# A change to a kernel

A Trainium2 kernel in Tile for eight cores. Each change is traced through the code before it is run; then its result is given, and at the end why.

## The inputs

From the reference program:

~~~python
kernel_name = 'mk_perceiver_d1_seqx_r2_32679e'
~~~

The reference program's inputs, by name, type and shape, before any split over the cores:

~~~text
x: bfloat16 [8, 128, 512]
ctx_1024: bfloat16 [8, 2048, 512]
L0_xattn_wq: bfloat16 [512, 512]
L0_xattn_bq: bfloat16 [512]
L0_xattn_wk: bfloat16 [512, 512]
L0_xattn_bk: bfloat16 [512]
L0_xattn_wv: bfloat16 [512, 512]
L0_xattn_bv: bfloat16 [512]
L0_xattn_wo: bfloat16 [512, 512]
L0_xattn_bo: bfloat16 [512]
L0_attn_Wq: bfloat16 [1024, 512]
L0_attn_Wk: bfloat16 [1024, 512]
L0_attn_Wv: bfloat16 [1024, 512]
L0_attn_Wo: bfloat16 [512, 1024]
L0_attn_lq1: bfloat16 [16, 32]
L0_attn_lk1: bfloat16 [16, 32]
L0_attn_lq2: bfloat16 [16, 32]
L0_attn_lk2: bfloat16 [16, 32]
L0_attn_rms_scale: bfloat16 [64]
L0_ffn_gate_w: bfloat16 [512, 8]
L0_ffn_gate_b: bfloat16 [8]
L0_ffn_expert_w: bfloat16 [8, 512, 512]
L0_ffn_expert_b: bfloat16 [8, 512]
~~~

## The kernel

This version passes the check below.

~~~python
from concourse import mybir
import concourse.bass as bass
from concourse.masks import make_identity
FP = mybir.dt.float32
BF = mybir.dt.bfloat16
AF = mybir.ActivationFunctionType
ALU = mybir.AluOpType
AX = mybir.AxisListType
ET = mybir.EngineType
CORES = ("core_a", "core_b", "hbm")
def input_shard_spec():
    return {"x": (CORES, None, None), "ctx_1024": (CORES, None, None)}
def kernel(tc, ins, outs):
    nc = tc.nc
    with tc.tile_pool(name="sb", bufs=1) as sb, tc.tile_pool(name="rot", bufs=2) as rot, \
            tc.tile_pool(name="ps", bufs=1, space=bass.MemoryType.PSUM) as ps:
        with tc.manual_schedule(engines={ET.PE, ET.DVE, ET.Activation, ET.Pool}):
            fin = compute(tc, nc, ins, sb, rot, ps)
        every = sb.tile([128, 2, 8, 256], BF, name="every", tag="PT2")
        with tc.collective(replica_groups=[list(range(8))], shared_outs=[every[:]], sems=2) as cc:
            for i in range(2):
                cc.remote_dma_broadcast_einops(every[:, i], fin[i][:], remote_sem=cc.sems[i], repeat="R p f -> S p R f")
            for i in range(2):
                cc.wait_inc(cc.sems[i], 16, acquire=[every[:, i]])
                nc.sync.dma_start(out=outs[0][:, :, i * 256:(i + 1) * 256].rearrange("r p f -> p r f"), in_=every[:, i])
def compute(tc, nc, ins, sb, rot, ps):
    x_d = ins["x"][0]
    ctx_d = ins["ctx_1024"][0]
    D, NCH = 512, 4
    SC = 32.0 ** -0.5
    V_, A_, G_, mm = nc.vector, nc.scalar, nc.gpsimd, nc.tensor.matmul
    def wtile(shape=(128, 512), dt=FP):
        return ps.tile(list(shape), dt, name="w", tag="w", bufs=2)
    def stile(shape=(128, 512), dt=FP):
        return ps.tile(list(shape), dt, name="s", tag="s", bufs=5)
    def otile(shape=(128, 512), dt=FP):
        return ps.tile(list(shape), dt, name="o", tag="o", bufs=1)
    def hslice(i):
        return slice(i * 256, (i + 1) * 256)
    def load_T(name, src, pieces=1):
        rows, cols = src.shape
        t = sb.tile([128, cols // 128, rows], BF, name=name, tag=name)
        r = rows // pieces
        for i in range(pieces):
            nc.sync.dma_start_transpose(out=t[:, :, i * r:(i + 1) * r], in_=src[i * r:(i + 1) * r, :])
        return t
    zz = sb.tile([128, 512], BF, name="zz")
    V_.memset(zz[:], 0.0)
    x_sb = sb.tile([128, D], BF, name="x_sb")
    A_.dma_start(out=x_sb[:], in_=x_d)
    A_.preload_act_table_set("natural_log_exp_and_others")
    bqk = sb.tile([128, 2, 4], BF, name="bqk")
    wk_d = ins["L0_xattn_wk"]
    wkT = sb.tile([128, 4, 512], BF, name="wkT")
    nc.sync.dma_start_transpose(out=wkT[:, :, 0:256], in_=wk_d[0:256, :])
    cT = [load_T("cT0", ctx_d[0:512, :])]
    with nc.allow_non_contiguous_dma(reason="small bias"):
        nc.sync.dma_start(out=bqk[:, 1], in_=ins["L0_xattn_bk"].rearrange("(m p) -> p m", p=128))
        nc.sync.dma_start_transpose(out=wkT[:, :, 256:512], in_=wk_d[256:512, :])
        wvT = load_T("wvT", ins["L0_xattn_wv"][:, :])
        wqT = load_T("wqT", ins["L0_xattn_wq"][:, :])
        nc.sync.dma_start(out=bqk[:, 0], in_=ins["L0_xattn_bq"].rearrange("(m p) -> p m", p=128))
    for c in range(1, NCH):
        cT.append(load_T(f"cT{c}", ctx_d[c * 512:(c + 1) * 512, :]))
    woT = load_T("woT", ins["L0_xattn_wo"][:, :])
    aqT = load_T("aqT", ins["L0_attn_Wq"][:, :])
    akT = load_T("akT", ins["L0_attn_Wk"][:, :])
    avT = load_T("avT", ins["L0_attn_Wv"][:, :])
    aoT = load_T("aoT", ins["L0_attn_Wo"][:, :])
    ident = sb.tile([128, 128], BF, name="ident")
    make_identity(nc, ident[:])
    V = [sb.tile([128, 16, 33], BF, name=f"V{i}") for i in range(16)]
    for i in range(16):
        G_.memset(V[i][:, :, 32:33], 1.0)
    maskn = sb.tile([128, 4, 128], BF, name="maskn")
    G_.memset(maskn[:], 0.0)
    G_.affine_select(out=maskn[:], in_=maskn[:], pattern=[[0, 4], [1, 128]], compare_op=ALU.is_ge,
                     fill=-1e30, base=0, channel_multiplier=-1)
    maskf = maskn[:].rearrange("p a b -> p (a b)")
    bo_r = sb.tile([1, D], BF, name="bo_r")
    G_.dma_start(out=bo_r[:], in_=ins["L0_xattn_bo"].rearrange("(o d) -> o d", o=1))
    bv_bc = sb.tile([128, D], BF, name="bv_bc")
    G_.dma_start(out=bv_bc[:], in_=ins["L0_xattn_bv"].rearrange("(o d) -> o d", o=1).broadcast_to([128, D]))
    lq = []
    for n in ("lq1", "lk1", "lq2", "lk2"):
        t = sb.tile([1, 16, 32], BF, name=n)
        G_.dma_start(out=t[:], in_=ins["L0_attn_" + n].rearrange("(o h) d -> o h d", o=1))
        lq.append(t)
    identn = sb.tile([128, 128], BF, name="identn")
    G_.tensor_scalar(identn[:], ident[:], -1.0, None, op0=ALU.mult)
    gb_bc = sb.tile([128, 8], BF, name="gb_bc")
    G_.dma_start(out=gb_bc[:], in_=ins["L0_ffn_gate_b"].rearrange("(o d) -> o d", o=1).broadcast_to([128, 8]))
    onesq = sb.tile([128, 128], BF, name="onesq")
    G_.memset(onesq[:], 1.0)
    gw = sb.tile([128, 4, 8], BF, name="gw")
    G_.dma_start(out=gw[:], in_=ins["L0_ffn_gate_w"].rearrange("(k p) e -> p k e", p=128))
    eb = sb.tile([128, D], BF, name="eb")
    G_.memset(eb[:], 0.0)
    wbp = sb.tile([128, 128], BF, name="wbp")
    G_.memset(wbp[:], 0.0)
    wT = sb.tile([128, 128], BF, name="wT")
    G_.dma_start(out=eb[0:8], in_=ins["L0_ffn_expert_b"][:, :])
    rs = sb.tile([128, 1], BF, name="rs")
    for i in range(2):
        G_.dma_start(out=rs[i * 64:(i + 1) * 64], in_=ins["L0_attn_rms_scale"].rearrange("(p o) -> p o", o=1))
    pr = []
    for a, b in ((0, 1), (2, 3)):
        t = sb.tile([1, 16, 32], FP, name="pr", tag=("aq", "ak")[a // 2])
        G_.tensor_tensor(out=t[:], in0=lq[a][:], in1=lq[b][:], op=ALU.mult)
        pr.append(t)
    eps = sb.tile([128, 1], FP, name="eps")
    V_.memset(eps[:], 1e-5)
    ones1 = sb.tile([1, 128], FP, name="ones1")
    V_.memset(ones1[:], 1.0)
    ones1b = sb.tile([1, 128], BF, name="ones1b")
    V_.memset(ones1b[:], 1.0)
    onec = sb.tile([128, 1], BF, name="onec")
    V_.memset(onec[:], 1.0)
    def warm(s, n):
        for _ in range(n):
            mm(s[:], lhsT=zz[:, 0:128], rhs=zz[:], start=True, stop=False, skip_group_check=True)
    def fill_mask(s):
        mm(s[:], lhsT=ident[:], rhs=maskf, start=True, stop=False, skip_group_check=True)
    def ln_mean_var(parts, name):
        st = sb.tile([128, len(parts), 6], FP, name=name + "st")
        mv = sb.tile([128, 2], FP, name=name + "mv")
        for i, p in enumerate(parts):
            V_.bn_stats(out=st[:, i], in_=p)
        V_.bn_aggr(out=mv[:], in_=st[:])
        return mv
    def ln_rstd(mv, name):
        rstd = sb.tile([128, 1], FP, name=name + "rs")
        A_.activation(rstd[:], mv[:, 1:2], AF.Ln, bias=eps[:], scale=1.0)
        A_.activation(rstd[:], rstd[:], AF.Exp, scale=-0.5)
        return rstd
    def ln_stats(parts, name):
        mv = ln_mean_var(parts, name)
        return mv, ln_rstd(mv, name)
    def ln_apply(parts, mv, rstd, name):
        h = sb.tile([128, 512], BF, name=name + "h", tag="lnh")
        hT = sb.tile([128, 4, 128], BF, name=name + "hT", tag="lnhT")
        xc = sb.tile([128, 256], FP, name=name + "xc", tag="lnxc")
        nmr = sb.tile([128, 1], FP, name=name + "nmr")
        V_.tensor_scalar(xc[:], parts[0], mv[:, 0:1], None, op0=ALU.subtract)
        V_.scalar_tensor_tensor(out=nmr[:], in0=mv[:, 0:1], scalar=-1.0, in1=rstd[:], op0=ALU.mult, op1=ALU.mult)
        V_.tensor_scalar(h[:, hslice(0)], xc[:], rstd[:], None, op0=ALU.mult)
        A_.activation(h[:, hslice(1)], parts[1], AF.Identity, bias=nmr[:], scale=rstd[:])
        return h, hT
    def ln_apply_T(parts, mv, rstd, name):
        h, hT = ln_apply(parts, mv, rstd, name)
        for i in range(2):
            h_transpose(h, hT, i)
        return hT
    def h_transpose(h, hT, i):
        p = (otile, stile)[i]((128, 2, 128), BF)
        for k in range(2):
            kk = i * 2 + k
            nc.tensor.transpose(p[:, k], h[:, kk * 128:(kk + 1) * 128], ident[:])
        V_.tensor_copy(hT[:, 2 * i:2 * i + 2], p[:])
    warm(stile(), 9)
    qT = sb.tile([128, 4, 128], BF, name="qT")
    KT = sb.tile([128, 4, 4, 512], BF, name="KT")
    PTc = [sb.tile([128, 16, 4, 128], BF, name=f"PT{c}", tag=f"PT{c}") for c in range(NCH)]
    bqkf = sb.tile([128, 2, 4], FP, name="bqkf")
    def K_mm(g):
        c, m = divmod(g, 4)
        kp = stile() if g < 2 else wtile()
        for k in range(4):
            mm(kp[:], lhsT=wkT[:, k, m * 128:(m + 1) * 128], rhs=cT[c][:, k], start=(k == 0), stop=(k == 3))
        return kp
    def K_unit(g):
        c, m = divmod(g, 4)
        kp = K_mm(g)
        if g < 4:
            A_.activation(KT[:, m, c], kp[:], AF.Identity, bias=bqkf[:, 1, m:m + 1])
        else:
            V_.tensor_scalar(KT[:, m, c], kp[:], bqkf[:, 1, m:m + 1], None, op0=ALU.add)
    def V_unit(kt):
        c, t = divmod(kt, 4)
        vp = wtile()
        for k in range(4):
            mm(vp[:], lhsT=cT[c][:, k, t * 128:(t + 1) * 128], rhs=wvT[:, k], start=(k == 0), stop=(k == 3))
        V_.tensor_tensor(out=V[kt][:, :, 0:32], in0=vp[:].rearrange("p (h d) -> p h d", d=32),
                         in1=bv_bc[:].rearrange("p (h d) -> p h d", d=32), op=ALU.add)
    def S_batch(g):
        c, m = divmod(g, 4)
        s = [stile() for _ in range(4)]
        for t in range(4):
            for j in range(4):
                r = slice(32 * j, 32 * j + 32)
                mm(s[j][:, t * 128:(t + 1) * 128], lhsT=KT[r, m, c, t * 128:(t + 1) * 128],
                   rhs=qT[r, m], start=True, stop=True)
        for j in range(4):
            A_.activation(PTc[c][:, m * 4 + j], s[j][:].rearrange("p (a b) -> p a b", b=128), AF.Exp, scale=SC)
    O = [None, None]
    okf = sb.tile([128, 64], BF, name="okf")
    okv = sb.tile([128, 64], FP, name="okv")
    okc = sb.tile([128, 64], FP, name="okc")
    rl = okv[:, 0:16].unsqueeze(2)
    def clamp(a, b):
        G_.tensor_scalar(okc[:, a:b], okv[:, a:b], 2.0 ** -60, 2.0 ** 60, op0=ALU.max, op1=ALU.min)
    def PV_unit(kt, g=0, heads=range(8)):
        c, t = divmod(kt, 4)
        if O[g] is None:
            O[g] = (otile, stile)[g]()
        for hh in heads:
            h = g * 8 + hh
            mm(O[g][:, hh * 33:(hh + 1) * 33], lhsT=PTc[c][:, h, t], rhs=V[kt][:, h],
               start=(kt == 0 and hh == 0), stop=(kt == 15), skip_group_check=True)
    mv, rstd = ln_stats([x_sb[:]], "ln1")
    h1, h1T = ln_apply([x_sb[:, hslice(0)], x_sb[:, hslice(1)]], mv, rstd, "ln1")
    V_.tensor_copy(bqkf[:, 1], bqk[:, 1])
    K_unit(0)
    K_unit(1)
    for i in range(2):
        h_transpose(h1, h1T, i)
    K_unit(2)
    K_unit(3)
    V_unit(0)
    V_unit(1)
    V_.tensor_copy(bqkf[:, 0], bqk[:, 0])
    qp = stile((128, 4, 128))
    for m in range(4):
        for k in range(4):
            mm(qp[:, m], lhsT=wqT[:, k, m * 128:(m + 1) * 128], rhs=h1T[:, k], start=(k == 0), stop=(k == 3))
    V_.tensor_tensor(out=qT[:], in0=qp[:], in1=bqkf[:, 0].unsqueeze(2).broadcast_to([128, 4, 128]), op=ALU.add)
    V_unit(2)
    plan = ["V3 K4", "V4 K5", "V5 K6", "V6 K7", "V7 K8", "V8 K9", "K10 P0 P1 P2", "K11 V9", "K12 V10", "K13 V11",
            "K14 P3 P4 P5", "K15 V12", "V13 P6 P7 P8", "V14 P9 P10 P11", "V15 P12 P13", "P14 P15"]
    for g in range(16):
        S_batch(g)
        for u in plan[g].split():
            {"K": K_unit, "V": V_unit, "P": PV_unit}[u[0]](int(u[1:]))
        if g == 6:
            sm = [sb.tile([1, 16], FP, name=f"sm{i}") for i in range(2)]
            ex = [sb.tile([1, 16], FP, name=f"ex{i}") for i in range(2)]
            V_.reduce_sum(out=sm[0][:], in_=pr[0][:], axis=AX.X)
        if g == 7:
            V_.reduce_sum(out=sm[1][:], in_=pr[1][:], axis=AX.X)
        if g == 9:
            for i in range(2):
                A_.activation(ex[i][:], sm[i][:], AF.Exp)
        if g == 10:
            rsf = sb.tile([128, 1], FP, name="rsf")
            V_.tensor_scalar(rsf[:], rs[:], 1.0 - 0.8, None, op0=ALU.mult)
            lam1 = sb.tile([1, 2, 16], FP, name="lam1")
            V_.scalar_tensor_tensor(out=lam1[:, 0], in0=ex[0][:], scalar=0.8, in1=ex[1][:], op0=ALU.add, op1=ALU.subtract)
            V_.scalar_tensor_tensor(out=lam1[:, 1], in0=lam1[:, 0], scalar=-1.0, in1=lam1[:, 0], op0=ALU.mult, op1=ALU.max)
            V_.tensor_scalar(lam1[:, 1], lam1[:, 1], 1.0, None, op0=ALU.add)
            V_.reciprocal(lam1[:, 1], lam1[:, 1])
    ewt = [sb.tile([128, 4, 4, 512], BF, name=f"ew{i}", tag=f"PT{i}") for i in range(2)]
    ew = [ewt[e // 4][:, e % 4] for e in range(8)]
    for e in range(8):
        nc.sync.dma_start(out=ew[e], in_=ins["L0_ffn_expert_w"][e].rearrange("(k p) d -> p k d", p=128))
    co = sb.tile([128, 16, 32], BF, name="co")
    cof = co[:].rearrange("p h d -> p (h d)")
    coT = sb.tile([128, 4, 128], BF, name="coT")
    xw = [wtile((128, 256)) for _ in range(2)]
    def resid(i):
        mm(xw[i][:], lhsT=ident[:], rhs=x_sb[:, hslice(i)], start=True, stop=False, skip_group_check=True)
        mm(xw[i][:], lhsT=ones1b[:], rhs=bo_r[:, hslice(i)], start=False, stop=False, skip_group_check=True)
    def norm(g):
        og = O[g][:, 0:264].rearrange("p (h d) -> p h d", d=33)
        hs = slice(g * 8, g * 8 + 8)
        V_.reciprocal(rl[:, hs], og[:, :, 32:33])
        V_.tensor_tensor(out=co[:, hs], in0=og[:, :, 0:32], in1=rl[:, hs].broadcast_to([128, 8, 32]), op=ALU.mult)
    def tr(g):
        p = otile((128, 2, 128), BF)
        for k in range(2):
            kk = g * 2 + k
            nc.tensor.transpose(p[:, k], cof[:, kk * 128:(kk + 1) * 128], ident[:])
        V_.tensor_copy(coT[:, 2 * g:2 * g + 2], p[:])
    def wo(hg, i):
        mm(xw[i][:], lhsT=coT[:, hg], rhs=woT[:, hg, hslice(i)], start=False, stop=(hg == 3), skip_group_check=True)
    norm(0)
    for kt in range(12):
        PV_unit(kt, 1)
    for kt in range(12, 16):
        PV_unit(kt, 1, range(4))
    tr(0)
    for kt in range(12, 16):
        PV_unit(kt, 1, range(4, 8))
    norm(1)
    clamp(0, 16)
    resid(0)
    resid(1)
    lam2 = sb.tile([128, 2, 16], FP, name="lam2")
    lps = stile((128, 2, 16))
    mm(lps[:], lhsT=ones1[:], rhs=lam1[:], start=True, stop=True)
    A_.activation(lam2[:], lps[:], AF.Copy)
    lam, la = lam2[:, 0], lam2[:, 1]
    tr(1)
    S2 = [stile() for _ in range(4)]
    for i in range(2):
        wo(0, i)
        wo(1, i)
    for i in range(2):
        wo(2, i)
        wo(3, i)
    xwa = [p[:] for p in xw]
    mv, rstd = ln_stats(xwa, "ln2")
    for j in (0, 1, 2, 3, 0, 1, 2):
        fill_mask(S2[j])
    h2T = ln_apply_T(xwa, mv, rstd, "ln2")
    x1h = sb.tile([128, D], BF, name="x1h")
    x1l = sb.tile([128, D], BF, name="x1l")
    for i in range(2):
        A_.activation(x1h[:, hslice(i)], xw[i][:], AF.Copy)
        V_.tensor_tensor(out=x1l[:, hslice(i)], in0=xw[i][:], in1=x1h[:, hslice(i)], op=ALU.subtract)
    aq = sb.tile([128, 8, 128], BF, name="aq", tag="aq")
    ak = sb.tile([128, 8, 128], BF, name="ak", tag="ak")
    V2 = sb.tile([128, 1024], BF, name="Vs")
    P2 = sb.tile([128, 8, 4, 128], BF, name="P2", tag="PT3")
    def qk_unit(half, dst, w, pt, eng, hT):
        p = pt((128, 4, 128))
        for kh in range(2):
            for mi in range(4):
                m = half * 4 + mi
                for k in range(2 * kh, 2 * kh + 2):
                    mm(p[:, mi], lhsT=w[:, k, m * 128:(m + 1) * 128], rhs=hT[:, k],
                       start=(k == 0 and mi == 0), stop=(k == 3), skip_group_check=True)
        if eng is A_:
            A_.activation(dst[:, half * 4:half * 4 + 4], p[:], AF.Copy)
        else:
            V_.tensor_copy(dst[:, half * 4:half * 4 + 4], p[:])
    def v_unit(half, pt, hT):
        p = pt()
        for k in range(4):
            mm(p[:], lhsT=hT[:, k], rhs=avT[:, k, half * 512:(half + 1) * 512], start=(k == 0), stop=(k == 3))
        V_.tensor_tensor(out=V2[:, half * 512:(half + 1) * 512].rearrange("p (h d) -> p h d", d=64),
                         in0=p[:].rearrange("p (h d) -> p h d", d=64),
                         in1=la[:, half * 8:half * 8 + 8].unsqueeze(2).broadcast_to([128, 8, 64]), op=ALU.mult)
    def s2_unit(half, S):
        for mi in range(4):
            for j in range(4):
                r = slice(32 * j, 32 * j + 32)
                m = half * 4 + mi
                mm(S[j][:, mi * 128:(mi + 1) * 128], lhsT=ak[r, m], rhs=aq[r, m], start=False, stop=(mi == 3), skip_group_check=True)
        for j in range(4):
            A_.activation(P2[:, half * 4 + j], S[j][:].rearrange("p (a b) -> p a b", b=128), AF.Exp, scale=SC)
    oc = sb.tile([128, 16, 64], BF, name="oc")
    ocf = oc[:].rearrange("p h d -> p (h d)")
    ocT = sb.tile([128, 8, 128], BF, name="ocT")
    yw = None
    post = [None, None]
    def l2(half):
        hs = slice(half * 8, half * 8 + 8)
        Lp = wtile((128, 2, 8))
        r2 = sb.tile([128, 8], FP, name=f"r2{half}")
        l1s = sb.tile([128, 8], FP, name=f"l1s{half}")
        for j in range(4):
            for mi in range(4):
                hl = 2 * mi + j // 2
                mm(Lp[:, j % 2, hl:hl + 1], lhsT=P2[:, half * 4 + j, mi], rhs=onec[:],
                   start=(j == 0 and mi == 0), stop=True, skip_group_check=True)
        b = 16 + half * 16
        il2, l1 = okv[:, b:b + 8], okv[:, b + 8:b + 16]
        V_.reciprocal(il2, Lp[:, 1])
        V_.tensor_copy(l1, Lp[:, 0])
        G_.tensor_tensor(out=r2[:], in0=il2, in1=lam[:, hs], op=ALU.mult)
        G_.tensor_tensor(out=r2[:], in0=r2[:], in1=l1, op=ALU.mult)
        G_.tensor_tensor(out=l1s[:], in0=l1, in1=la[:, hs], op=ALU.mult)
        G_.tensor_tensor(out=l1s[:], in0=l1s[:], in1=l1s[:], op=ALU.mult)
        clamp(b, b + 16)
        return r2, l1s
    def pv2(half, r2, l1s):
        Oh = [(otile if half == 0 and i == 0 else stile)() for i in range(2)]
        t2 = rot.tile([128, 512], BF, name="t2", tag="t2b")
        for comp in (1, 0):
            for j in (comp, comp + 2):
                for mi in range(4):
                    hl = 2 * mi + j // 2
                    h = half * 8 + hl
                    mm(Oh[comp][:, hl * 64:(hl + 1) * 64], lhsT=P2[:, half * 4 + j, mi], rhs=V2[:, h * 64:(h + 1) * 64],
                       start=(j < 2 and mi == 0), stop=(comp == 1), skip_group_check=True)
        V_.tensor_tensor(out=t2[:].rearrange("p (h d) -> p h d", d=64), in0=Oh[1][:].rearrange("p (h d) -> p h d", d=64),
                         in1=r2[:].unsqueeze(2).broadcast_to([128, 8, 64]), op=ALU.mult)
        sq = rot.tile([128, 8, 64], BF, name="sq", tag="sq")
        post[half] = (Oh[0], t2, sq, l1s)
    def sub2(half):
        o, t2, sq, l1s = post[half]
        mm(o[:], lhsT=identn[:], rhs=t2[:], start=False, stop=True, skip_group_check=True)
        A_.activation(sq[:], o[:].rearrange("p (h d) -> p h d", d=64), AF.Square)
    def rms2(half):
        o, t2, sq, l1s = post[half]
        ss = okv[:, 48 + half * 8:56 + half * 8]
        V_.reduce_sum(out=ss, in_=sq[:], axis=AX.X)
        V_.scalar_tensor_tensor(out=ss, in0=l1s[:], scalar=64e-5, in1=ss, op0=ALU.mult, op1=ALU.add)
        rr = sb.tile([128, 8], FP, name=f"rr{half}")
        A_.activation(rr[:], ss, AF.Ln, scale=1.0 / 64)
        A_.activation(rr[:], rr[:], AF.Exp, scale=-0.5)
        clamp(48 + half * 8, 56 + half * 8)
        return rr
    def oc2(half, rr):
        o = post[half][0]
        V_.tensor_tensor(out=oc[:, half * 8:half * 8 + 8], in0=o[:].rearrange("p (h d) -> p h d", d=64),
                         in1=rr[:].unsqueeze(2).broadcast_to([128, 8, 64]), op=ALU.mult)
    def tr2(half):
        p = stile((128, 4, 128), BF)
        for k in range(4):
            kk = half * 4 + k
            nc.tensor.transpose(p[:, k], ocf[:, kk * 128:(kk + 1) * 128], ident[:])
        A_.activation(ocT[:, half * 4:half * 4 + 2], p[:, 0:2], AF.Copy, scale=rsf[:])
        V_.tensor_scalar(ocT[:, half * 4 + 2:half * 4 + 4], p[:, 2:4], rsf[:], None, op0=ALU.mult)
    def softmax_rows(parts, Pm, l):
        n = len(parts)
        mx = rot.tile([128, 4], FP, name="emx", tag="emx")
        nb = rot.tile([128, 1], FP, name="enb", tag="enb")
        for c in range(n):
            V_.reduce_max(out=mx[:, c:c + 1], in_=parts[c], axis=AX.X)
        V_.reduce_max(out=nb[:], in_=mx[:, 0:n], axis=AX.X)
        V_.tensor_scalar(nb[:], nb[:], -SC, None, op0=ALU.mult)
        for c in range(n):
            A_.activation(Pm[c], parts[c], AF.Exp, scale=SC, bias=nb[:], accum_out=l[:, c:c + 1])
    def at(t, i):
        return t[:, bass.ds(i, 1)].squeeze(1)
    def exact():
        scr = sb.tile([128, 2, 16, 128], BF, name="scr", tag="PT3")
        scn = sb.tile([128, 2, 16, 64], FP, name="scn", tag="cT1")
        Pm, Pt = scr[:, 0], scr[:, 1]
        qm = sb.tile([128, 48, 128], BF, name="qm", tag="PT2")
        hm = sb.tile([128, 4], FP, name="hm")
        lx = sb.tile([128, 4], FP, name="lx")
        rx = sb.tile([128, 1], FP, name="rx")
        V_.memset(hm[:], 0.0)
        for j in range(4):
            V_.memset(hm[32 * j:32 * j + 32, j:j + 1], 1.0)
        def mask_heads(out, src):
            for j in range(4):
                V_.tensor_scalar(out.rearrange("p (m j) q -> p m j q", j=4)[:, :, j], src, hm[:, j:j + 1], None, op0=ALU.mult)
        mask_heads(qm[:, 0:16], qT[:])
        with tc.For_i(0, 16, 1) as h:
            s = [stile() for _ in range(4)]
            for c in range(4):
                mm(s[c][:], lhsT=at(qm, h), rhs=at(KT, h // 4)[:, c], start=True, stop=True)
            softmax_rows([t[:] for t in s], [Pm[:, 4 * c:4 * c + 4].rearrange("p a b -> p (a b)") for c in range(4)], lx)
            for c in range(4):
                p = stile((128, 4, 128), BF)
                for t in range(4):
                    nc.tensor.transpose(p[:, t], Pm[:, 4 * c + t], ident[:])
                V_.tensor_copy(Pt[:, 4 * c:4 * c + 4], p[:])
            o = otile((128, 33))
            for kt in range(16):
                mm(o[:], lhsT=Pt[:, kt], rhs=at(V[kt], h), start=(kt == 0), stop=(kt == 15))
            V_.reciprocal(rx[:], o[:, 32:33])
            V_.tensor_scalar(at(co, h), o[:, 0:32], rx[:], None, op0=ALU.mult)
        for g in range(2):
            tr(g)
        x1a = [p[:] for p in x2w]
        for i in range(2):
            mm(x1a[i], lhsT=ident[:], rhs=x_sb[:, hslice(i)], start=True, stop=False, skip_group_check=True)
            mm(x1a[i], lhsT=ones1b[:], rhs=bo_r[:, hslice(i)], start=False, stop=False, skip_group_check=True)
            for k in range(4):
                mm(x1a[i], lhsT=coT[:, k], rhs=woT[:, k, hslice(i)], start=False, stop=(k == 3), skip_group_check=True)
        mv, rstd = ln_stats(x1a, "ln2e")
        hT = ln_apply_T(x1a, mv, rstd, "ln2e")
        for i in range(2):
            A_.activation(x1h[:, hslice(i)], x1a[i], AF.Copy)
            V_.tensor_tensor(out=x1l[:, hslice(i)], in0=x1a[i], in1=x1h[:, hslice(i)], op=ALU.subtract)
        with tc.For_i(0, 8, 1) as m:
            for dst, w in ((aq, aqT), (ak, akT)):
                p = stile((128, 128))
                for k in range(4):
                    mm(p[:], lhsT=w[:, k, bass.ds(m * 128, 128)], rhs=hT[:, k], start=(k == 0), stop=(k == 3))
                V_.tensor_copy(at(dst, m), p[:])
        for half in range(2):
            v_unit(half, stile, hT)
        on = scn[:]
        mask_heads(qm[:, 16:48], aq[:])
        with tc.For_i(0, 16, 1) as h:
            for comp in range(2):
                s = stile((128, 128))
                mm(s[:], lhsT=maskn[:, 0], rhs=ident[:], start=True, stop=False, skip_group_check=True)
                mm(s[:], lhsT=at(qm, h * 2 + (16 + comp)), rhs=at(ak, h // 2), start=False, stop=True, skip_group_check=True)
                softmax_rows([s[:]], [Pm[:, comp]], lx)
                V_.reciprocal(rx[:], lx[:, 0:1])
                p = stile((128, 128), BF)
                nc.tensor.transpose(p[:], Pm[:, comp], ident[:])
                V_.tensor_copy(Pt[:, comp], p[:])
                o = otile((128, 64))
                mm(o[:], lhsT=Pt[:, comp], rhs=V2[:, bass.ds(h * 64, 64)], start=True, stop=True)
                V_.tensor_scalar(at(on[:, comp], h), o[:], rx[:], None, op0=ALU.mult)
        V_.tensor_tensor(out=on[:, 1], in0=on[:, 1], in1=lam.unsqueeze(2).broadcast_to([128, 16, 64]), op=ALU.mult)
        V_.tensor_tensor(out=on[:, 0], in0=on[:, 0], in1=on[:, 1], op=ALU.subtract)
        V_.tensor_tensor(out=on[:, 1], in0=on[:, 0], in1=on[:, 0], op=ALU.mult)
        sx = sb.tile([128, 16], FP, name="sx")
        la2 = sb.tile([128, 16], FP, name="la2")
        V_.reduce_sum(out=sx[:], in_=on[:, 1], axis=AX.X)
        V_.tensor_tensor(out=la2[:], in0=la, in1=la, op=ALU.mult)
        V_.scalar_tensor_tensor(out=sx[:], in0=la2[:], scalar=64e-5, in1=sx[:], op0=ALU.mult, op1=ALU.add)
        A_.activation(sx[:], sx[:], AF.Ln, scale=1.0 / 64)
        A_.activation(sx[:], sx[:], AF.Exp, scale=-0.5)
        V_.tensor_tensor(out=oc[:], in0=on[:, 0], in1=sx[:].unsqueeze(2).broadcast_to([128, 16, 64]), op=ALU.mult)
        x1_to_x2()
        for half in range(2):
            tr2(half)
        wo2()
    def x1_to_x2():
        for i in range(2):
            mm(x2w[i][:], lhsT=ident[:], rhs=x1h[:, hslice(i)], start=True, stop=False, skip_group_check=True)
            mm(x2w[i][:], lhsT=ident[:], rhs=x1l[:, hslice(i)], start=False, stop=False, skip_group_check=True)
    def wo2():
        for half in range(2):
            for i in range(2):
                for k in range(half * 4, half * 4 + 4):
                    mm(x2w[i][:], lhsT=ocT[:, k], rhs=aoT[:, k, hslice(i)], start=False, stop=(k == 7), skip_group_check=True)
    qk_unit(0, aq, aqT, otile, A_, h2T)
    qk_unit(0, ak, akT, stile, V_, h2T)
    qk_unit(1, aq, aqT, wtile, V_, h2T)
    s2_unit(0, S2)
    qk_unit(1, ak, akT, wtile, V_, h2T)
    S3 = [stile() for _ in range(4)]
    for j in range(4):
        fill_mask(S3[j])
    s2_unit(1, S3)
    v_unit(0, otile, h2T)
    la0 = l2(0)
    v_unit(1, stile, h2T)
    la1 = l2(1)
    pv2(0, *la0)
    pv2(1, *la1)
    x2w = [wtile((128, 256)) for _ in range(2)]
    yw = stile()
    sub2(0)
    sub2(1)
    x1_to_x2()
    rr0 = rms2(0)
    rr1 = rms2(1)
    oc2(0, rr0)
    oc2(1, rr1)
    warm(yw, 8)
    V_.tensor_tensor(out=okf[:], in0=okv[:], in1=okc[:], op=ALU.is_equal)
    tr2(0)
    tr2(1)
    flag = sb.tile([1, 1], mybir.dt.int32, name="flag")
    fs = sb.tile([1, 64], FP, name="fs")
    fa = sb.tile([1, 1], FP, name="fa")
    fp = otile((1, 64))
    mm(fp[:], lhsT=onec[:], rhs=okf[:], start=True, stop=True)
    A_.activation(fs[:], fp[:], AF.Copy, accum_out=fa[:])
    A_.activation(flag[:], fa[:], AF.Copy)
    wo2()
    rv = nc.values_load(flag[:], min_val=0, max_val=8192)
    with tc.If(rv < 8192):
        exact()
    x2a = [p[:] for p in x2w]
    mv = ln_mean_var(x2a, "ln3")
    warm(stile(), 5)
    nm = sb.tile([128, 1], FP, name="nm")
    h3 = sb.tile([128, 512], BF, name="h3", tag="lnh")
    h3T = sb.tile([128, 4, 128], BF, name="h3T", tag="lnhT")
    V_.tensor_scalar(nm[:], mv[:, 0:1], -1.0, None, op0=ALU.mult)
    V_.tensor_scalar(h3[:, hslice(0)], x2a[0], mv[:, 0:1], None, op0=ALU.subtract)
    A_.activation(h3[:, hslice(1)], x2a[1], AF.Identity, bias=nm[:])
    rstd = ln_rstd(mv, "ln3")
    for i in range(2):
        h_transpose(h3, h3T, i)
    gp = stile((128, 8))
    for k in range(4):
        mm(gp[:], lhsT=h3T[:, k], rhs=gw[:, k], start=(k == 0), stop=(k == 3))
    lg = sb.tile([128, 8], FP, name="lg")
    V_.scalar_tensor_tensor(out=lg[:], in0=gp[:], scalar=rstd[:], in1=gb_bc[:], op0=ALU.mult, op1=ALU.add)
    gm = sb.tile([128, 1], FP, name="gm")
    V_.reduce_max(out=gm[:], in_=lg[:], axis=AX.X, negate=True)
    ge = sb.tile([128, 8], FP, name="ge")
    gs = sb.tile([128, 1], FP, name="gs")
    A_.activation(ge[:], lg[:], AF.Exp, bias=gm[:], accum_out=gs[:])
    V_.tensor_scalar(gs[:], gs[:], 0.1, None, op0=ALU.mult)
    wsel = sb.tile([128, 8], FP, name="wsel")
    ws = sb.tile([128, 1], FP, name="ws")
    V_.scalar_tensor_tensor(out=wsel[:], in0=ge[:], scalar=gs[:], in1=ge[:], op0=ALU.is_ge, op1=ALU.mult, accum_out=ws[:])
    wz = sb.tile([128, 1], FP, name="wz")
    V_.scalar_tensor_tensor(out=wz[:], in0=ws[:], scalar=0.0, in1=ws[:], op0=ALU.is_equal, op1=ALU.add)
    V_.reciprocal(wz[:], wz[:])
    wb = wbp
    wr = sb.tile([128, 8], FP, name="wr")
    dg = sb.tile([128, 4, 128], BF, name="dg")
    V_.tensor_scalar(wr[:], wsel[:], wz[:], rstd[:], op0=ALU.mult, op1=ALU.mult)
    for e in (0,):
        A_.activation(dg[:, e], ident[:], AF.Copy, scale=wr[:, 4 + e:5 + e])
    for e in (1, 2, 3):
        V_.tensor_scalar(dg[:, e], ident[:], wr[:, 4 + e:5 + e], None, op0=ALU.mult)
    V_.tensor_scalar(wb[:, 0:8], wsel[:], wz[:], None, op0=ALU.mult)
    wrow = sb.tile([128, 4, 128], BF, name="wrow")
    hw = sb.tile([128, 4, 4, 128], BF, name="hw", tag="cT1")
    tmp = sb.tile([128, 2, 512], FP, name="tmp", tag="cT2")
    zz2 = sb.tile([128, 2, 512], FP, name="zz2", tag="cT3")
    fin = [sb.tile([128, 256], BF, name=f"fin{i}") for i in range(2)]
    ys = [stile() for _ in range(4)]
    def y_mm(e, ks):
        for k in ks:
            mm(ys[e][:], lhsT=h3T[:, k], rhs=ew[e][:, k], start=(k == 0), stop=(k == 3))
    y_mm(0, range(4))
    y_mm(1, range(4))
    y_mm(2, range(3))
    bc = otile((128, 4, 128))
    mm(bc[:], lhsT=onesq[:], rhs=dg[:], start=True, stop=True)
    A_.activation(wrow[:], bc[:], AF.Copy)
    y_mm(2, range(3, 4))
    y_mm(3, range(1))
    wTp = stile((128, 128), BF)
    nc.tensor.transpose(wTp[:], wb[:], ident[:])
    A_.activation(wT[:], wTp[:], AF.Copy)
    y_mm(3, range(1, 4))
    t0, t1 = tmp[:, 0], tmp[:, 1]
    t2 = t0
    V_.tensor_scalar(t0, ys[0][:], wr[:, 0:1], None, op0=ALU.mult)
    V_.scalar_tensor_tensor(out=t1, in0=ys[1][:], scalar=wr[:, 1:2], in1=t0, op0=ALU.mult, op1=ALU.add)
    for e in range(4):
        V_.tensor_tensor(out=hw[:, e], in0=h3T[:], in1=wrow[:, e].unsqueeze(1).broadcast_to([128, 4, 128]), op=ALU.mult)
    A_.activation(zz2[:, 0], ys[2][:], AF.Copy, scale=wr[:, 2:3])
    A_.activation(zz2[:, 1], ys[3][:], AF.Copy, scale=wr[:, 3:4])
    for i in range(2):
        G_.tensor_tensor(out=zz2[:, 0, hslice(i)], in0=zz2[:, 0, hslice(i)], in1=zz2[:, 1, hslice(i)], op=ALU.add)
    for i in range(2):
        mm(x2w[i][:], lhsT=wT[:], rhs=eb[:, hslice(i)], start=False, stop=False, skip_group_check=True)
        for e in range(4):
            for k in range(4):
                mm(x2w[i][:], lhsT=hw[:, e, k], rhs=ew[4 + e][:, k, hslice(i)], start=False, stop=(e == 3 and k == 3),
                   skip_group_check=True)
        V_.tensor_tensor(out=t2[:, hslice(i)], in0=t1[:, hslice(i)], in1=zz2[:, 0, hslice(i)], op=ALU.add)
        V_.tensor_tensor(out=fin[i][:], in0=x2w[i][:], in1=t2[:, hslice(i)], op=ALU.add)
    return fin
~~~

## The check

Each version is built for the chip and then run in the instruction-level simulator with its race detector on. The run must end, and the outputs must be finite and agree with the reference within bounds. A version can fail by a data race, a semaphore race, a deadlock, NaN or inf, wrong values, a read of memory that it has not written, or a refusal by the build. The simulator fills memory that was never written with NaN and refuses most reads of bytes that still belong to an earlier tile. Tile gives a tile its slot at its first write; tiles of one tag take their slots in the order in which the code first writes them, while other ready work may be reordered; a deadlock over slots is found when the kernel is built.

## Change 1, to the kernel above

~~~diff
--- before.py
+++ after.py
@@ -77,8 +77,9 @@
     G_.affine_select(out=maskn[:], in_=maskn[:], pattern=[[0, 4], [1, 128]], compare_op=ALU.is_ge,
                      fill=-1e30, base=0, channel_multiplier=-1)
     maskf = maskn[:].rearrange("p a b -> p (a b)")
-    bo_r = sb.tile([1, D], BF, name="bo_r")
-    G_.dma_start(out=bo_r[:], in_=ins["L0_xattn_bo"].rearrange("(o d) -> o d", o=1))
+    bo_r = sb.tile([128, D], BF, name="bo_r")
+    V_.memset(bo_r[:], 0.0)
+    G_.dma_start(out=bo_r[0:1], in_=ins["L0_xattn_bo"].rearrange("(o d) -> o d", o=1))
     bv_bc = sb.tile([128, D], BF, name="bv_bc")
     G_.dma_start(out=bv_bc[:], in_=ins["L0_xattn_bv"].rearrange("(o d) -> o d", o=1).broadcast_to([128, D]))
     lq = []
@@ -112,8 +113,6 @@
     V_.memset(eps[:], 1e-5)
     ones1 = sb.tile([1, 128], FP, name="ones1")
     V_.memset(ones1[:], 1.0)
-    ones1b = sb.tile([1, 128], BF, name="ones1b")
-    V_.memset(ones1b[:], 1.0)
     onec = sb.tile([128, 1], BF, name="onec")
     V_.memset(onec[:], 1.0)
     def warm(s, n):
@@ -192,19 +191,19 @@
                    rhs=qT[r, m], start=True, stop=True)
         for j in range(4):
             A_.activation(PTc[c][:, m * 4 + j], s[j][:].rearrange("p (a b) -> p a b", b=128), AF.Exp, scale=SC)
-    O = [None, None]
+    O = [None, None, None]
+    heads_of = (range(0, 8), range(8, 12), range(12, 16))
     okf = sb.tile([128, 64], BF, name="okf")
     okv = sb.tile([128, 64], FP, name="okv")
     okc = sb.tile([128, 64], FP, name="okc")
     rl = okv[:, 0:16].unsqueeze(2)
     def clamp(a, b):
         G_.tensor_scalar(okc[:, a:b], okv[:, a:b], 2.0 ** -60, 2.0 ** 60, op0=ALU.max, op1=ALU.min)
-    def PV_unit(kt, g=0, heads=range(8)):
+    def PV_unit(kt, g=0):
         c, t = divmod(kt, 4)
         if O[g] is None:
-            O[g] = (otile, stile)[g]()
-        for hh in heads:
-            h = g * 8 + hh
+            O[g] = (otile, stile, stile)[g]()
+        for hh, h in enumerate(heads_of[g]):
             mm(O[g][:, hh * 33:(hh + 1) * 33], lhsT=PTc[c][:, h, t], rhs=V[kt][:, h],
                start=(kt == 0 and hh == 0), stop=(kt == 15), skip_group_check=True)
     mv, rstd = ln_stats([x_sb[:]], "ln1")
@@ -258,44 +257,42 @@
     xw = [wtile((128, 256)) for _ in range(2)]
     def resid(i):
         mm(xw[i][:], lhsT=ident[:], rhs=x_sb[:, hslice(i)], start=True, stop=False, skip_group_check=True)
-        mm(xw[i][:], lhsT=ones1b[:], rhs=bo_r[:, hslice(i)], start=False, stop=False, skip_group_check=True)
+        mm(xw[i][:], lhsT=onesq[:], rhs=bo_r[:, hslice(i)], start=False, stop=False, skip_group_check=True)
     def norm(g):
-        og = O[g][:, 0:264].rearrange("p (h d) -> p h d", d=33)
-        hs = slice(g * 8, g * 8 + 8)
+        n = len(heads_of[g])
+        og = O[g][:, 0:33 * n].rearrange("p (h d) -> p h d", d=33)
+        hs = slice(heads_of[g][0], heads_of[g][0] + n)
         V_.reciprocal(rl[:, hs], og[:, :, 32:33])
-        V_.tensor_tensor(out=co[:, hs], in0=og[:, :, 0:32], in1=rl[:, hs].broadcast_to([128, 8, 32]), op=ALU.mult)
-    def tr(g):
-        p = otile((128, 2, 128), BF)
-        for k in range(2):
-            kk = g * 2 + k
-            nc.tensor.transpose(p[:, k], cof[:, kk * 128:(kk + 1) * 128], ident[:])
-        V_.tensor_copy(coT[:, 2 * g:2 * g + 2], p[:])
+        V_.tensor_tensor(out=co[:, hs], in0=og[:, :, 0:32], in1=rl[:, hs].broadcast_to([128, n, 32]), op=ALU.mult)
+    def tr(ks):
+        p = otile((128, len(ks), 128), BF)
+        for i, k in enumerate(ks):
+            nc.tensor.transpose(p[:, i], cof[:, k * 128:(k + 1) * 128], ident[:])
+        V_.tensor_copy(coT[:, ks[0]:ks[-1] + 1], p[:])
     def wo(hg, i):
         mm(xw[i][:], lhsT=coT[:, hg], rhs=woT[:, hg, hslice(i)], start=False, stop=(hg == 3), skip_group_check=True)
     norm(0)
-    for kt in range(12):
+    for kt in range(16):
         PV_unit(kt, 1)
-    for kt in range(12, 16):
-        PV_unit(kt, 1, range(4))
-    tr(0)
-    for kt in range(12, 16):
-        PV_unit(kt, 1, range(4, 8))
     norm(1)
-    clamp(0, 16)
-    resid(0)
-    resid(1)
+    tr((0, 1))
+    for kt in range(16):
+        PV_unit(kt, 2)
+    norm(2)
+    tr((2,))
     lam2 = sb.tile([128, 2, 16], FP, name="lam2")
     lps = stile((128, 2, 16))
     mm(lps[:], lhsT=ones1[:], rhs=lam1[:], start=True, stop=True)
     A_.activation(lam2[:], lps[:], AF.Copy)
+    resid(0)
+    resid(1)
     lam, la = lam2[:, 0], lam2[:, 1]
-    tr(1)
     S2 = [stile() for _ in range(4)]
+    for k in range(3):
+        for i in range(2):
+            wo(k, i)
+    tr((3,))
     for i in range(2):
-        wo(0, i)
-        wo(1, i)
-    for i in range(2):
-        wo(2, i)
         wo(3, i)
     xwa = [p[:] for p in xw]
     mv, rstd = ln_stats(xwa, "ln2")
@@ -444,12 +441,11 @@
                 mm(o[:], lhsT=Pt[:, kt], rhs=at(V[kt], h), start=(kt == 0), stop=(kt == 15))
             V_.reciprocal(rx[:], o[:, 32:33])
             V_.tensor_scalar(at(co, h), o[:, 0:32], rx[:], None, op0=ALU.mult)
-        for g in range(2):
-            tr(g)
+        tr(range(4))
         x1a = [p[:] for p in x2w]
         for i in range(2):
             mm(x1a[i], lhsT=ident[:], rhs=x_sb[:, hslice(i)], start=True, stop=False, skip_group_check=True)
-            mm(x1a[i], lhsT=ones1b[:], rhs=bo_r[:, hslice(i)], start=False, stop=False, skip_group_check=True)
+            mm(x1a[i], lhsT=onesq[:], rhs=bo_r[:, hslice(i)], start=False, stop=False, skip_group_check=True)
             for k in range(4):
                 mm(x1a[i], lhsT=coT[:, k], rhs=woT[:, k, hslice(i)], start=False, stop=(k == 3), skip_group_check=True)
         mv, rstd = ln_stats(x1a, "ln2e")
~~~

### Trace

**Step 1. The diff in order.**
- Hunk 1: `bo_r` grows from [1, 512] to [128, 512] BF, gets `V_.memset(bo_r[:], 0.0)`, and its DMA lands on `bo_r[0:1]`.
- Hunk 2: `ones1b` and its memset go.
- Hunk 3: `O` gets three entries; `heads_of` splits heads 8 / 4 / 4; `PV_unit` loses `heads`; groups 1 and 2 take tag `s`.
- Hunk 4: `resid` uses `onesq` against the 128-row `bo_r`; `norm` is sized by `heads_of`; `tr` takes a list of chunks. The tail is reordered: `clamp(0, 16)`, `resid` and the old `tr` calls leave their places, while `norm(2)`, `tr((2,))` and `tr((3,))` arrive. `resid` now follows `lps`.
- Hunk 5: `exact` calls `tr(range(4))` and uses `onesq`.

**Step 2. The bias matmul.** Does a contraction over 128 rows still give `bo`? `onesq` is [128, 128] of ones, written by `G_.memset(onesq[:], 1.0)` well before `resid`. `bo_r` is zero on rows 1..127 and holds `bo` on row 0, so every output row gets 1·bo + 127·0. Both operands are BF in SBUF with K = 128. The memset covers the whole tile before the DMA overwrites row 0. That write-after-write crosses DVE and the Pool queue, but both go through the tile `bo_r`, so Tile orders them. The memset depends on nothing, so Pool waits on something that always completes. Sound.

**Step 3. Is `ones1b` used elsewhere?** Its uses were in `resid` and `exact`, and both now name `onesq`. The matmul for `lps` uses `ones1`, which stays. No dangling name.

**Step 4. `PV_unit` indices.**
- g=0: `enumerate(range(0, 8))` gives hh=0,h=0 up to hh=7,h=7, columns 0..263.
- g=1: hh=0,h=8 up to hh=3,h=11, columns 0..131.
- g=2: hh=0,h=12 up to hh=3,h=15, columns 0..131.

`start` is set only at kt=0, hh=0. The Trainium skill's PSUM page says that such a first matmul clears the written-bits of the whole bank in its quadrants, so hh=1..3 at kt=0 find clear bits and overwrite, while kt=1..15 accumulate. O[1] and O[2] are separate tiles, so neither `start` clears the other's bank. The plan's calls `PV_unit(int(u[1:]))` still match the signature.

**Step 5. `norm`.** For g=1: n=4, `og` is O[1][:, 0:132] viewed as 4×33, hs = 8:12. `rl[:, hs]` is [128, 4, 1], broadcast to [128, 4, 32]. For g=2, hs = 12:16. Together with g=0 all of `okv[:, 0:16]` and all 16 heads of `co` are written. Shapes agree, and each tensor op has one PSUM input.

**Step 6. `tr` and `wo` data.** `tr((0, 1))` reads `cof` 0:256, heads 0..7, written by `norm(0)`. `tr((2,))` reads 256:384, heads 8..11, from `norm(1)`. `tr((3,))` reads 384:512, heads 12..15, from `norm(2)`. The copies land on coT 0:2, 2:3 and 3:4. `wo(0..2)` run before `tr((3,))`, and `wo(3, i)` after it with `stop=True`. `resid` precedes every `wo`, so `start=True` comes first on each `xw` bank. In `exact`, `tr(range(4))` makes a (128, 4, 128) BF tile, 1024 bytes of one bank, and copies coT[:, 0:4]. Fine.

**Step 7. Can the slots lock?** Tag `o` has one slot, taken by O[0], then the tr(0,1), tr(2) and tr(3) outputs. O[0] is released by `norm(0)`, and each transpose tile by its own `V_.tensor_copy`. DVE order is norm(0), norm(1), copy 01, norm(2), copy 2, copy 3; PE order is PV1, T01, PV2, T2, `lps`, `resid`, wo 0..2, T3, wo 3. Each consumer waits for a producer earlier in the other queue, so there is no cycle.

Tag `s` has five slots: after the four tiles of S_batch(15) come O[1], O[2], `lps`, S2[0..3]. O[2] and `lps` reuse tiles freed by the last Exps. S2[2] and S2[3] can take the slots of O[1] and O[2], which norm(1) and norm(2) release before any `fill_mask`. The `h_transpose` tile can then take the slot of `lps`, freed by the copy to `lam2`. Later demand is as before. No lock.

**Step 8. What followed from the removed `clamp(0, 16)`?** The passing code ran it after `norm(1)`: `G_.tensor_scalar(okc[:, a:b], okv[:, a:b], ...)` with a=0, b=16. Is it moved anywhere? No added line contains `clamp`. The remaining calls are:
- `clamp(b, b + 16)` in `l2`, b = 16 + half·16: columns 16:32 and 32:48.
- `clamp(48 + half * 8, 56 + half * 8)` in `rms2`: columns 48:56 and 56:64.

The union is 16:64. `okc` is made by `sb.tile([128, 64], FP, name="okc")` with no memset, and no other line writes it. So okc[:, 0:16], 16 fp32 columns on 128 partitions, is written by nobody.

**Step 9. Is that range read?** `V_.tensor_tensor(out=okf[:], in0=okv[:], in1=okc[:], op=ALU.is_equal)` reads all 64 columns, outside any branch, on every run. okv 0:16 holds the reciprocals from `norm`; the matching okc columns hold the simulator's NaN fill. `okc` has its own tag at one buffer, so these are never-written bytes rather than an earlier tile's.

**Step 10. Could it pass anyway?** Comparing with NaN would give 0, so `okf` would stay finite and the count would be 48·128 = 6144 < 8192. `tc.If(rv < 8192)` would then take `exact()`, which recomputes the result. So no NaN need reach the output, and E is not the natural outcome. The check, however, counts a read of memory the version has not written as a failure in itself, and this read is unconditional.

**Step 11. Weighing.** Bias, head split, transposes and slots close. What remains is certain on every schedule: the full-width `is_equal` over `okc` meets sixteen columns whose only writer was deleted. The forecast is a failure by a read of never-written memory. Less likely alternatives are NaN being reported at that instruction, or the slow path silently covering for it.

Verdict before the run: it reads memory that it has not written, or goes out of bounds (chance of passing: 7 in 100).

### Result

The version read memory that it had not written, or went out of bounds.

~~~text
concourse.bass_interp.WorkerFailure: Worker process crashed during simulation: 1 (exit code 1), 2 (exit code 1), 3 (exit code 1), 4 (exit code 1), 5 (exit code 1), 6 (exit code 1), 7 (exit code 1), 8 (exit code 1)
Worker 1 raised RuntimeError: Attempt to read data for sbuf tensor okc_239 (id: 67) accessed memory that's partially uninitialized
(The other workers' errors are in this exception's `raised`, and on stderr.)
~~~

## Trying a fix

Steps 8 and 9 found this fault. The message names tensor `okc_239` as partially uninitialized: columns 0:16 of `okc`, whose only writer `clamp(0, 16)` the change deleted, are read by the full-width `is_equal`. A single restored `clamp(0, 16)` must come after `norm(2)`, once all of okv 0:16 exists.

~~~diff
--- before.py
+++ after.py
@@ -280,4 +280,5 @@
         PV_unit(kt, 2)
     norm(2)
+    clamp(0, 16)
     tr((2,))
     lam2 = sb.tile([128, 2, 16], FP, name="lam2")
~~~

The restored clamp writes `okc` 0:16 from reciprocals that `norm(0)`, `norm(1)` and `norm(2)` have all written, so the 64-column comparison finds every column written. It runs on Pool between SBUF tiles, takes no new slot and waits only for DVE work already queued. The remaining risk is a second fault in the reordered tail or in the larger `bo_r`, which the stop at `okc` may have hidden; steps 2 to 6 of the trace make that unlikely. Chance of passing: 88 in 100.

The patched version passed the check.

The pass confirms that the restored clamp supplies the missing columns, and the check found no second fault behind it; the patched version was not run on a chip. It cures the fault, and the head split, the wider `bo_r` and the reordered tail stay. One Pool instruction returns, waiting for all three `norm` calls. Another place, not run, is inside `norm`, with `clamp(hs.start, hs.stop)` after its reciprocal.

## Why change 1 failed

The deciding rule is that each byte a DVE instruction such as this `is_equal` reads needs an earlier writer, even where the value only feeds a guard. It comes from the stated check. Before the change, `clamp(0, 16)` after `norm(1)` met it, since two `norm` calls then filled all sixteen reciprocals.

A chip is harmed too: per the code, stale bytes would decide the flag. A single mismatch sends the run into `exact()`; a match in all sixteen columns on every partition would leave those reciprocals without their range test (not run).

The trace in hindsight. The forecast was right. Steps 8 and 9 decided it and hold: one united the remaining ranges, the other added the unconditional full-width read. The result settles the doubt in steps 10 and 11: the simulator refused the read itself, so neither a NaN report nor the covering by `exact()` came first. The patched version's pass agrees with steps 2 to 7, which found the rest of the change sound, though it tests those hunks only together, and the one in `exact()` only where that branch is taken.

To carry over. When a change removes a call that fills part of a buffer, unite the column ranges of the remaining writers and compare them with the widest later read, even if the buffer only feeds a guard.
